# A change to a kernel

A Trainium2 kernel in raw Bass. Each change is traced through the code before it is run; then its result is given, and at the end why.

## The inputs

From the reference program:

~~~python
kernel_name = 'mk_dlrm_tower_d1_rec_r8_28b0a1'
~~~

The reference program's inputs, by name, type and shape:

~~~text
dense_ctx: float32 [1024, 16]
ids: int32 [1024, 39]
tbl_0: float32 [125000, 16]
tbl_1: float32 [125000, 16]
tbl_2: float32 [125000, 16]
tbl_3: float32 [12500, 16]
tbl_4: float32 [12500, 16]
tbl_5: float32 [1250, 16]
tbl_6: float32 [12500, 16]
tbl_7: float32 [12500, 16]
tbl_8: float32 [125000, 16]
tbl_9: float32 [1000, 16]
tbl_10: float32 [1000, 16]
tbl_11: float32 [1000, 16]
tbl_12: float32 [125000, 16]
tbl_13: float32 [12500, 16]
tbl_14: float32 [12500, 16]
tbl_15: float32 [1000, 16]
tbl_16: float32 [125000, 16]
tbl_17: float32 [125000, 16]
tbl_18: float32 [12500, 16]
tbl_19: float32 [1250, 16]
tbl_20: float32 [12500, 16]
tbl_21: float32 [12500, 16]
tbl_22: float32 [125000, 16]
tbl_23: float32 [1250, 16]
tbl_24: float32 [1250, 16]
tbl_25: float32 [12500, 16]
tbl_26: float32 [1000, 16]
tbl_27: float32 [125000, 16]
tbl_28: float32 [12500, 16]
tbl_29: float32 [125000, 16]
tbl_30: float32 [1000, 16]
tbl_31: float32 [12500, 16]
tbl_32: float32 [125000, 16]
tbl_33: float32 [12500, 16]
tbl_34: float32 [1000, 16]
tbl_35: float32 [1250, 16]
tbl_36: float32 [12500, 16]
tbl_37: float32 [1000, 16]
tbl_38: float32 [1250, 16]
W_top1: float32 [208, 512]
b_top1: float32 [512]
W_top2: float32 [512, 256]
b_top2: float32 [256]
W_top3: float32 [256, 1]
L0_rec_W0: float32 [1521, 128]
L0_rec_W1: float32 [2496, 128]
~~~

## The kernel

This version passes the check below.

~~~python
from contextlib import ExitStack
import numpy as np
import concourse.bass as bass
from concourse import mybir
F32 = mybir.dt.float32
F32R = mybir.dt.float32r
BF16 = mybir.dt.bfloat16
I32 = mybir.dt.int32
ALU = mybir.AluOpType
ACT = mybir.ActivationFunctionType
AX = mybir.AxisListType
P = 128
B, FIELDS, D = 1024, 39, 16
L = 128
HID = L // 2
DENSE, H1, H2 = 16, 512, 256
GROUPS = B // P
DT = D // 2
TILE = DT * P
BANK = 512
TILES = 2 * GROUPS
SHIFTS = FIELDS // 2 + 1
PER0 = P // FIELDS
C0 = -(-SHIFTS // PER0)
C1 = -(-FIELDS // 2)
K0 = PER0 * FIELDS
BLOCK = C0 + C1
CHUNKS = TILES * BLOCK
BODY = 2 * BLOCK
FIRST = C0 + BLOCK
BODIES = GROUPS - 1
LAST = FIRST + (BODIES - 1) * BODY
TAIL = FIRST + BODIES * BODY
NZ, NBUF = 6, 9
LOW = ["p" if q % 2 else "v" for q in range(BLOCK)]
LOW_EARLY = "v-"
REP_AHEAD, PROD_AHEAD, HIGH_AHEAD, LOW_AHEAD = 5, 4, 3, 3
Q_HID, Q_SPLIT, Q_SUM, Q_COPIES, Q_TURN, Q_KEEP = C0 - 1, 13, 3, 16, 18, 22
Q_DIRECT = C0 + 3
Q_GATHER = next(q for q in range(Q_SPLIT + 1, BLOCK) if LOW[q + LOW_AHEAD] == "p")
def rows0(c):
    return FIELDS * (min(SHIFTS, PER0 * c + PER0) - PER0 * c)
def place(n):
    k, q = (0, n) if n < C0 else (1 + (n - C0) // BLOCK, (n - C0) % BLOCK)
    if n >= TAIL:
        k, q = 2 * BODIES + 2, n - TAIL + C0
    return (k, 0, q, q) if q < C0 else (k, 1, q - C0, q)
def kind(n):
    return LOW_EARLY[n % len(LOW_EARLY)] if n < FIRST - NBUF else LOW[place(n)[3]]
def counts(wanted):
    out = [0]
    for n in range(CHUNKS):
        out.append(out[-1] + wanted(kind(n)))
    return out
BEFORE = {who: counts(lambda w, who=who: w == who) for who in "vp"}
BEFORE["high"] = counts(lambda w: w != "-")
def through(what, n, T):
    before = BEFORE[what]
    return before[n + 1] + (before[FIRST + BODY] - before[FIRST]) * T
def program(nc, dense_t, ids, tables, w0_a, w0_b, w1, sel0, sel1, eye16, eye32,
            wt1, bt1, wt2, bt2, wt3, y):
    with ExitStack() as ctx:
        def sb(name, shape, dt):
            return ctx.enter_context(nc.sbuf_tensor(name, shape, dt))
        def psum(name, shape, dt):
            return ctx.enter_context(nc.psum_tensor(name, shape, dt))
        def sem(name):
            return ctx.enter_context(nc.semaphore(name))
        w0_sb = sb("w0_sb", [K0, C0, L], F32)
        w0_high, w0_low = sb("w0_high", [K0, C0, L], F32R), sb("w0_low", [K0, C0, L], F32R)
        w1_sb = sb("w1_sb", [P, C1, L], F32)
        w1_high, w1_low = sb("w1_high", [P, C1, L], F32R), sb("w1_low", [P, C1, L], F32R)
        sel0_sb, sel1_sb = sb("sel0_sb", [K0, C0, P], BF16), sb("sel1_sb", [K0, C1, P], BF16)
        eye16_sb, eye32_sb = sb("eye16_sb", [P, P], BF16), sb("eye32_sb", [P, P], F32)
        wt3_sb = sb("wt3_sb", [P, H2 // P], F32)
        bt1_sb, bt2_sb = sb("bt1_sb", [P, H1 // P], F32), sb("bt2_sb", [P, H2 // P], F32)
        ids_sb = sb("ids_sb", [P, FIELDS], I32)
        gathered = sb("gathered", [P, FIELDS, D], F32)
        copies_b = sb("copies_b", [P, D, PER0, FIELDS], F32)
        parts_b = sb("parts_b", [P, D, 3, FIELDS], BF16)
        rest_b = sb("rest_b", [P, D, FIELDS], F32)
        x_copies = sb("x_copies", [P, 2, TILE], F32)
        x_parts = sb("x_parts", [K0, 2, TILE], BF16)
        hidden = sb("hidden", [P, 2, TILE], F32)
        z = sb("z", [P, NZ, TILE], F32)
        z_high, z_low = sb("z_high", [P, NBUF, TILE], F32R), sb("z_low", [P, NBUF, TILE], F32R)
        direct0, cur1 = sb("direct0", [HID, 2, TILE], F32), sb("cur1", [P, 2, TILE], F32)
        top_dir, top_cur = sb("top_dir", [HID + DENSE, B], F32), sb("top_cur", [P, B], F32)
        w0_t = z[0:K0, 0, 0:C0 * L].rearrange("p (c l) -> p c l", c=C0)
        wt1_cur, wt1_dir = x_copies[:, 0, 0:H1], x_copies[0:HID + DENSE, 0, H1:2 * H1]
        wt2_sb = x_copies[:, 1, :].rearrange("p (c n) -> p c n", c=H1 // P)
        mlp1, mlp2 = z[:, 0:H1 // P, :], z[:, H1 // P:H1 // P + H2 // P, :]
        y_sb = hidden[0:1, 0, :]
        acc0, acc1 = psum("acc0", [P, TILE], F32), psum("acc1", [P, TILE], F32)
        rep = psum("rep", [P, 2, TILE], F32)
        weights_in, sel_in, eye_in, top_in = sem("weights_in"), sem("sel_in"), sem("eye_in"), sem("top_in")
        w_summed, w_high_done, w_low_done = sem("w_summed"), sem("w_high_done"), sem("w_low_done")
        ids_in, rows_in = sem("ids_in"), sem("rows_in")
        split_step = sem("split_step")
        parts_ready, copies_ready = sem("parts_ready"), sem("copies_ready")
        parts_turned, copies_turned = sem("parts_turned"), sem("copies_turned")
        parts_kept, copies_kept = sem("parts_kept"), sem("copies_kept")
        rep_done, prod_done, main_done = sem("rep_done"), sem("prod_done"), sem("main_done")
        high_done, low_v_done, low_p_done = sem("high_done"), sem("low_v_done"), sem("low_p_done")
        hid_done, cur1_done = sem("hid_done"), sem("cur1_done")
        direct_summed, cur_summed = sem("direct_summed"), sem("cur_summed")
        mlp_mm, mlp_act, mlp_vec, y_out = sem("mlp_mm"), sem("mlp_act"), sem("mlp_vec"), sem("y_out")
        block = ctx.enter_context(nc.Block())
        def turned_to(k_tile, of):
            if of == "copies":
                return acc1 if k_tile == 1 else acc0
            to = rep[:, k_tile, 0:BANK] if k_tile < 2 else acc0[:, 0:BANK]
            return to.bitcast(BF16)
        @block.sync
        def _(sp):
            sp.dma_start(ids_sb[:, :], ids[0, :, :]).then_inc(ids_in, 16)
            for dst, src in ((w0_sb[:, :, :], w0_a), (w0_t, w0_b), (w1_sb[:, :, :], w1)):
                sp.dma_start(dst, src).then_inc(weights_in, 16)
            for dst, src in ((eye16_sb, eye16), (eye32_sb, eye32)):
                sp.dma_start(dst[:, :], src).then_inc(eye_in, 16)
            for dst, src in ((sel0_sb, sel0), (sel1_sb, sel1)):
                sp.dma_start(dst[:, :, :], src).then_inc(sel_in, 16)
            for dst, src in ((top_dir[HID:, :], dense_t), (wt3_sb[:, :], wt3),
                             (bt1_sb[:, :], bt1), (bt2_sb[:, :], bt2)):
                sp.dma_start(dst, src).then_inc(top_in, 16)
            with sp.Fori(1, GROUPS) as j:
                sp.wait_ge(rows_in, j * (16 * FIELDS))
                sp.dma_start(ids_sb[:, :], ids[bass.ds(j, 1), :, :].rearrange("j p f -> (j p) f"))\
                  .then_inc(ids_in, 16)
            sp.wait_ge(prod_done, TAIL)
            for dst, src in ((wt1_cur, wt1[HID:HID + L, :]), (wt1_dir[0:HID, :], wt1[0:HID, :]),
                             (wt1_dir[HID:, :], wt1[HID + L:, :]), (wt2_sb, wt2)):
                sp.dma_start(dst, src).then_inc(top_in, 16)
            for h in range(2):
                sp.wait_ge(mlp_act, 6 + h + 1)
                sp.dma_start(y[:, h * BANK:(h + 1) * BANK], y_sb[:, h * BANK:(h + 1) * BANK])\
                  .then_inc(y_out, 16)
            sp.wait_ge(y_out, 32)
        @block.gpsimd
        def _(pool):
            def gather(f):
                pool.indirect_dma_start(
                    out=gathered[:, f, :], out_offset=None, in_=tables[f],
                    in_offset=bass.IndirectOffsetOnAxis(ap=ids_sb[:, f:f + 1], axis=0)).then_inc(rows_in, 16)
            def low(n, T):
                pool.wait_ge(high_done, through("high", n, T))
                if n >= NBUF:
                    pool.wait_ge(main_done, n - NBUF + 1 + BODY * T)
                k, layer, c, q = place(n)
                rows, buf = (P if layer else rows0(c)), n % NBUF
                pool.tensor_tensor(z_low[0:rows, buf, :], z[0:rows, n % NZ, :],
                                   z_high[0:rows, buf, :].bitcast(F32), ALU.subtract).then_inc(low_p_done, 1)
            def step(n, T=0):
                k, layer, c, q = place(n)
                group = (k + 3) // 2 if k % 2 and q >= Q_GATHER else (k + 2) // 2
                if k % 2 and q == Q_GATHER and group < GROUPS:
                    pool.wait_ge(parts_ready, group + T)
                    pool.wait_ge(copies_ready, group + T)
                    pool.wait_ge(ids_in, 16 * (group + 1) + 16 * T)
                if n + LOW_AHEAD < CHUNKS and kind(n + LOW_AHEAD) == "p":
                    low(n + LOW_AHEAD, T)
                if group in range(2, GROUPS):
                    at = (q - Q_GATHER) % BLOCK if k % 2 and q >= Q_GATHER else \
                        q + (BLOCK - Q_GATHER if k % 2 == 0 else BODY - Q_GATHER)
                    room = BODY - Q_GATHER + Q_SPLIT
                    for f in range(at * FIELDS // room, min(at + 1, room) * FIELDS // room):
                        gather(f)
            pool.wait_ge(ids_in, 16)
            for f in range(FIELDS):
                gather(f)
            pool.wait_ge(parts_ready, 1)
            pool.wait_ge(copies_ready, 1)
            pool.wait_ge(ids_in, 32)
            for f in range(FIELDS):
                gather(f)
            for n in range(LOW_AHEAD):
                if kind(n) == "p":
                    low(n, 0)
            for n in range(FIRST):
                step(n)
            with pool.Fori(0, BODIES - 2) as T:
                for n in range(FIRST, FIRST + BODY):
                    step(n, T)
            for n in range(LAST - BODY, CHUNKS):
                step(n)
        @block.scalar
        def _(act):
            def copies(j, T=0):
                act.wait_ge(rows_in, 16 * FIELDS * (j + 1) + 16 * FIELDS * T)
                if j >= 1:
                    act.wait_ge(copies_turned, 2 * j + 2 * T)
                nc.scalar.activation(copies_b[:, :, :, :],
                                     gathered[:, :, :].rearrange("p f d -> p d f").unsqueeze(2)
                                     .broadcast_to([P, D, PER0, FIELDS]), ACT.Copy).then_inc(copies_ready, 1)
            def keep_copies(k_tile, T=0):
                act.wait_ge(copies_turned, k_tile + 1 + 2 * T)
                nc.scalar.activation(x_copies[0:K0, k_tile % 2, :], turned_to(k_tile, "copies")[0:K0, :],
                                     ACT.Copy).then_inc(copies_kept, 1)
            def keep_parts(k_tile, T=0):
                act.wait_ge(parts_turned, k_tile + 1 + 2 * T)
                nc.scalar.activation(x_parts[:, k_tile % 2, :], turned_to(k_tile, "parts")[0:K0, :],
                                     ACT.Copy).then_inc(parts_kept, 1)
            def high(n, T=0):
                k, layer, c, q = place(n)
                if kind(n) == "-":
                    return
                act.wait_ge(prod_done, n + 1 + BODY * T)
                if n >= NBUF:
                    act.wait_ge(main_done, n - NBUF + 1 + BODY * T)
                rows, buf = (P if layer else rows0(c)), n % NBUF
                nc.scalar.activation(z_high[0:rows, buf, :], z[0:rows, n % NZ, :], ACT.Copy).then_inc(high_done, 1)
            def keep_layer0(k, n, T):
                act.wait_ge(main_done, n + 1 + BODY * T)
                if k >= 2:
                    act.wait_ge(prod_done, n - Q_HID + BODY * T)
                if k >= 2 and k % 2 == 0:
                    act.wait_ge(direct_summed, k // 2 + T)
                half = k % 2
                nc.scalar.activation(hidden[0:HID, half, :], acc0[0:HID, :], ACT.Relu)
                nc.scalar.activation(hidden[HID:P, half, :], acc0[0:HID, :], ACT.Relu)
                nc.scalar.activation(direct0[:, half, :], acc0[HID:P, :], ACT.Relu).then_inc(hid_done, 1)
            def keep_layer1(k, n, T):
                act.wait_ge(main_done, n + 1 + BODY * T)
                if k >= 3 and (k - 1) % 2 == 0:
                    act.wait_ge(cur_summed, (k - 1) // 2 + T)
                nc.scalar.activation(cur1[:, (k - 1) % 2, :], acc1[:, :], ACT.Relu).then_inc(cur1_done, 1)
            def step(n, T=0):
                k, layer, c, q = place(n)
                if n + HIGH_AHEAD < CHUNKS:
                    high(n + HIGH_AHEAD, T)
                if layer == 0 and q == Q_HID:
                    keep_layer0(k, n, T)
                if k % 2 and q == Q_SPLIT and (k + 1) // 2 < GROUPS:
                    copies((k + 1) // 2, T)
                if 1 <= k < TILES - 1:
                    if q == Q_COPIES:
                        keep_copies(k + 1, T)
                    if q == Q_KEEP:
                        act.wait_ge(rep_done, n - q + BLOCK + BODY * T)
                        keep_parts(k + 1, T)
                if q == BLOCK - 1:
                    keep_layer1(k, n, T)
            act.wait_ge(w_summed, 1)
            nc.scalar.activation(w0_high[:, :, :], w0_sb[:, :, :], ACT.Copy).then_inc(w_high_done, 1)
            act.wait_ge(weights_in, 48)
            nc.scalar.activation(w1_high[:, :, :], w1_sb[:, :, :], ACT.Copy).then_inc(w_high_done, 1)
            copies(0)
            for k_tile in range(2):
                keep_copies(k_tile)
                keep_parts(k_tile)
            for n in range(HIGH_AHEAD):
                high(n)
            for n in range(FIRST):
                step(n)
            with act.Fori(0, BODIES - 1) as T:
                for n in range(FIRST, FIRST + BODY):
                    step(n, T)
            for n in range(LAST, CHUNKS):
                step(n)
            act.wait_ge(top_in, 128)
            for h in range(2):
                cols = slice(h * BANK, (h + 1) * BANK)
                for m in (0, 2):
                    act.wait_ge(mlp_mm, 4 * h + m + 1)
                    src = (acc0, acc1)[m // 2][:, 0:BANK] if h == 0 else rep[:, m // 2, 0:BANK]
                    nc.scalar.activation(mlp1[:, m, cols], src, ACT.Relu, bias=bt1_sb[:, m:m + 1])\
                      .then_inc(mlp_act, 1)
            for h in range(2):
                cols = slice(h * BANK, (h + 1) * BANK)
                act.wait_ge(mlp_mm, 8 + 2 * h + 1)
                nc.scalar.activation(mlp2[:, 0, cols], (acc0, acc1)[h][:, 0:BANK], ACT.Relu,
                                     bias=bt2_sb[:, 0:1]).then_inc(mlp_act, 1)
            for h in range(2):
                act.wait_ge(mlp_mm, 12 + h + 1)
                nc.scalar.activation(y_sb[:, h * BANK:(h + 1) * BANK], rep[0:1, h, 0:BANK], ACT.Copy)\
                  .then_inc(mlp_act, 1)
        @block.vector
        def _(dve):
            def split(j, T=0):
                dve.wait_ge(rows_in, 16 * FIELDS * (j + 1) + 16 * FIELDS * T)
                if j >= 1:
                    dve.wait_ge(parts_turned, 2 * j + 2 * T)
                x = gathered[:, :, :].rearrange("p f d -> p d f")
                nc.vector.tensor_copy(parts_b[:, :, 0, :], x).then_inc(split_step, 1)
                dve.wait_ge(split_step, 3 * j + 1 + 3 * T)
                nc.vector.tensor_tensor(rest_b[:, :, :], x, parts_b[:, :, 0, :], ALU.subtract).then_inc(split_step, 1)
                dve.wait_ge(split_step, 3 * j + 2 + 3 * T)
                nc.vector.tensor_copy(parts_b[:, :, 1, :], rest_b[:, :, :]).then_inc(split_step, 1)
                dve.wait_ge(split_step, 3 * j + 3 + 3 * T)
                nc.vector.tensor_tensor(parts_b[:, :, 2, :], rest_b[:, :, :], parts_b[:, :, 1, :],
                                        ALU.subtract).then_inc(parts_ready, 1)
            def product(n, T=0):
                k, layer, c, q = place(n)
                rows, buf = (P if layer else rows0(c)), n % NBUF
                dve.wait_ge(rep_done, n + 1 + BODY * T)
                if c == 0:
                    dve.wait_ge(*((hid_done, k + 2 * T) if layer else (copies_kept, k + 1 + 2 * T)))
                if n >= NZ:
                    who = kind(n - NZ)
                    if who == "-":
                        dve.wait_ge(main_done, n - NZ + 1 + BODY * T)
                    if who == "p":
                        dve.wait_ge(low_p_done, through("p", n - NZ, T))
                other = hidden[:, (k - 1) % 2, :] if layer else x_copies[0:rows, k % 2, :]
                nc.vector.tensor_tensor(z[0:rows, n % NZ, :], rep[0:rows, n % 2, :], other, ALU.mult)\
                  .then_inc(prod_done, 1)
            def low(n, T=0):
                k, layer, c, q = place(n)
                if kind(n) != "v":
                    return
                dve.wait_ge(high_done, through("high", n, T))
                if n >= NBUF:
                    dve.wait_ge(main_done, n - NBUF + 1 + BODY * T)
                rows, buf = (P if layer else rows0(c)), n % NBUF
                nc.vector.tensor_tensor(z_low[0:rows, buf, :], z[0:rows, n % NZ, :],
                                        z_high[0:rows, buf, :].bitcast(F32), ALU.subtract).then_inc(low_v_done, 1)
            def sum_d(dst, src):
                return nc.vector.tensor_reduce(dst, src.rearrange("p h (d b) -> p b (h d)", b=P), AX.X, ALU.add)
            def sum_direct(j, T=0):
                dve.wait_ge(hid_done, 2 * j + 2 + 2 * T)
                sum_d(top_dir[0:HID, bass.ds(j * P + P * T, P)], direct0[:, :, :]).then_inc(direct_summed, 1)
            def sum_cur(j, T=0):
                dve.wait_ge(cur1_done, 2 * j + 2 + 2 * T)
                sum_d(top_cur[:, bass.ds(j * P + P * T, P)], cur1[:, :, :]).then_inc(cur_summed, 1)
            def step(n, T=0):
                k, layer, c, q = place(n)
                if n + PROD_AHEAD < CHUNKS:
                    product(n + PROD_AHEAD, T)
                if n + LOW_AHEAD < CHUNKS:
                    low(n + LOW_AHEAD, T)
                if k % 2 and q == Q_SPLIT and (k + 1) // 2 < GROUPS:
                    split((k + 1) // 2, T)
                if k % 2 and k >= 3 and q == Q_SUM:
                    sum_cur((k - 3) // 2, T)
                if k % 2 and q == Q_DIRECT:
                    sum_direct((k - 1) // 2, T)
            dve.wait_ge(weights_in, 48)
            nc.vector.tensor_tensor(w0_sb[:, :, :], w0_sb[:, :, :], w0_t, ALU.add).then_inc(w_summed, 1)
            dve.wait_ge(w_high_done, 2)
            nc.vector.tensor_tensor(w0_low[:, :, :], w0_sb[:, :, :], w0_high[:, :, :].bitcast(F32),
                                    ALU.subtract).then_inc(w_low_done, 1)
            nc.vector.tensor_tensor(w1_low[:, :, :], w1_sb[:, :, :], w1_high[:, :, :].bitcast(F32),
                                    ALU.subtract).then_inc(w_low_done, 1)
            split(0)
            for n in range(PROD_AHEAD):
                product(n)
                if n >= PROD_AHEAD - LOW_AHEAD:
                    low(n - PROD_AHEAD + LOW_AHEAD)
            for n in range(FIRST):
                step(n)
            with dve.Fori(0, BODIES - 1) as T:
                for n in range(FIRST, FIRST + BODY):
                    step(n, T)
            for n in range(LAST, CHUNKS):
                step(n)
            sum_cur(GROUPS - 1)
            dve.wait_ge(top_in, 128)
            for h in range(2):
                cols = slice(h * BANK, (h + 1) * BANK)
                for m in (1, 3):
                    dve.wait_ge(mlp_mm, 4 * h + m + 1)
                    src = (acc0, acc1)[m // 2][:, BANK:] if h == 0 else rep[:, m // 2, BANK:]
                    nc.vector.tensor_scalar(mlp1[:, m, cols], src, bt1_sb[:, m:m + 1], 0.0, ALU.add, ALU.max)\
                      .then_inc(mlp_vec, 1)
            for h in range(2):
                cols = slice(h * BANK, (h + 1) * BANK)
                dve.wait_ge(mlp_mm, 8 + 2 * h + 2)
                nc.vector.tensor_scalar(mlp2[:, 1, cols], (acc0, acc1)[h][:, BANK:], bt2_sb[:, 1:2], 0.0,
                                        ALU.add, ALU.max).then_inc(mlp_vec, 1)
        @block.tensor
        def _(pe):
            def turn(k_tile, of, T=0):
                group = k_tile // 2
                src, eye, ready, done = {
                    "copies": (copies_b, eye32_sb, copies_ready, copies_turned),
                    "parts": (parts_b, eye16_sb, parts_ready, parts_turned)}[of]
                pe.wait_ge(ready, group + 1 + T)
                if k_tile >= 2:
                    pe.wait_ge(*((hid_done, k_tile + 2 * T) if of == "copies" else (copies_kept, k_tile + 1 + 2 * T)))
                to = turned_to(k_tile, of)
                for d in range(DT):
                    last = nc.tensor.transpose(to[0:K0, d * P:(d + 1) * P],
                                               src[:, (k_tile % 2) * DT + d, :, :], eye[:, :])
                last.then_inc(done, 1)
            def repeat(n, T=0):
                k, layer, c, q = place(n)
                if layer == 0 and c == 0:
                    pe.wait_ge(parts_kept, k + 1 + 2 * T)
                if n == 1:
                    pe.wait_ge(parts_kept, 2)
                if n >= 2:
                    pe.wait_ge(prod_done, n - 1 + BODY * T)
                sel, half = (sel1_sb, (k - 1) % 2) if layer else (sel0_sb, k % 2)
                for h in range(0, TILE, BANK):
                    last = nc.tensor.matmul(rep[:, n % 2, h:h + BANK], sel[:, c, :],
                                            x_parts[:, half, h:h + BANK], start=True, stop=True)
                last.then_inc(rep_done, 1)
            def weigh(n, T=0):
                k, layer, c, q = place(n)
                rows, buf = (P if layer else rows0(c)), n % NBUF
                if kind(n) == "-":
                    pe.wait_ge(prod_done, n + 1 + BODY * T)
                elif kind(n) == "v":
                    pe.wait_ge(low_v_done, through("v", n, T))
                else:
                    pe.wait_ge(low_p_done, through("p", n, T))
                if c == 0 and layer == 0:
                    pe.wait_ge(parts_kept, max(k + 1, 2) + 2 * T)
                    pe.wait_ge(copies_kept, max(k + 1, 2) + 2 * T)
                    if k >= 1:
                        pe.wait_ge(hid_done, k + 2 * T)
                if c == 0 and layer == 1 and k >= 2:
                    pe.wait_ge(cur1_done, k - 1 + 2 * T)
                acc = acc1 if layer else acc0
                last_c = C1 - 1 if layer else C0 - 1
                if kind(n) == "-":
                    passes = [(w1_sb if layer else w0_sb, z, n % NZ)]
                else:
                    high, low = (w1_high, w1_low) if layer else (w0_high, w0_low)
                    passes = [(high, z_high, buf), (low, z_high, buf), (high, z_low, buf)]
                for i, (w, zz, at) in enumerate(passes):
                    for h in range(0, TILE, BANK):
                        last = nc.tensor.matmul(acc[:, h:h + BANK], w[0:rows, c, :], zz[0:rows, at, h:h + BANK],
                                                start=(c == 0 and i == 0),
                                                stop=(c == last_c and i == len(passes) - 1))
                last.then_inc(main_done, 1)
            def step(n, T=0):
                k, layer, c, q = place(n)
                weigh(n, T)
                if n + REP_AHEAD < CHUNKS:
                    repeat(n + REP_AHEAD, T)
                if 1 <= k < TILES - 1:
                    if q == Q_COPIES - 1:
                        turn(k + 1, "copies", T)
                    if q == Q_TURN:
                        turn(k + 1, "parts", T)
            pe.wait_ge(eye_in, 32)
            pe.wait_ge(sel_in, 32)
            for k_tile in range(2):
                turn(k_tile, "copies")
                turn(k_tile, "parts")
            for n in range(REP_AHEAD):
                if n == 2:
                    break
                repeat(n)
            pe.wait_ge(w_low_done, 2)
            for n in range(2, REP_AHEAD):
                repeat(n)
            for n in range(FIRST):
                step(n)
            with pe.Fori(0, BODIES - 1) as T:
                for n in range(FIRST, FIRST + BODY):
                    step(n, T)
            for n in range(LAST, CHUNKS):
                step(n)
            pe.wait_ge(top_in, 128)
            pe.wait_ge(direct_summed, GROUPS)
            pe.wait_ge(cur_summed, GROUPS)
            for h in range(2):
                cols = slice(h * BANK, (h + 1) * BANK)
                for m in range(H1 // P):
                    space = (acc0, acc1)[m // 2] if h == 0 else rep[:, m // 2, :]
                    out = space[:, (m % 2) * BANK:(m % 2 + 1) * BANK]
                    nc.tensor.matmul(out, wt1_cur[:, m * P:(m + 1) * P], top_cur[:, cols], start=True, stop=False)
                    nc.tensor.matmul(out, wt1_dir[:, m * P:(m + 1) * P], top_dir[:, cols], start=False, stop=True)\
                      .then_inc(mlp_mm, 1)
            for h in range(2):
                cols = slice(h * BANK, (h + 1) * BANK)
                pe.wait_ge(mlp_act, 2 * h + 2)
                pe.wait_ge(mlp_vec, 2 * h + 2)
                for m in range(H2 // P):
                    out = (acc0, acc1)[h][:, m * BANK:(m + 1) * BANK]
                    for c in range(H1 // P):
                        last = nc.tensor.matmul(out, wt2_sb[:, c, m * P:(m + 1) * P], mlp1[:, c, cols],
                                                start=(c == 0), stop=(c == H1 // P - 1))
                    last.then_inc(mlp_mm, 1)
            for h in range(2):
                cols = slice(h * BANK, (h + 1) * BANK)
                pe.wait_ge(mlp_act, 4 + h + 1)
                pe.wait_ge(mlp_vec, 4 + h + 1)
                for c in range(H2 // P):
                    last = nc.tensor.matmul(rep[0:1, h, 0:BANK], wt3_sb[:, c:c + 1], mlp2[:, c, cols],
                                            start=(c == 0), stop=(c == H2 // P - 1))
                last.then_inc(mlp_mm, 1)
def layout():
    shifts = list(range(1, SHIFTS - 1)) + [0, SHIFTS - 1]
    pair_a, pair_b = np.full((K0, C0), FIELDS * FIELDS), np.full((K0, C0), FIELDS * FIELDS)
    sel0, sel1 = np.zeros((3, FIELDS, C0, P)), np.zeros((3, FIELDS, C1, P))
    for at, s in enumerate(shifts):
        c, r = divmod(at, PER0)
        for j in range(FIELDS):
            i = (j + s) % FIELDS
            pair_a[r * FIELDS + j, c] = i * FIELDS + j
            if s:
                pair_b[r * FIELDS + j, c] = j * FIELDS + i
            sel0[:, i, c, r * FIELDS + j] = 1
    for i in range(FIELDS):
        sel1[:, i, i // 2, (i % 2) * HID:(i % 2 + 1) * HID] = 1
    return pair_a, pair_b, sel0.reshape(K0, C0, P), sel1.reshape(K0, C1, P)
def kernel(**inputs):
    import concourse.bacc as bacc
    import ml_dtypes
    from concourse.bass_utils import run_bass_kernel_spmd
    a = {k: np.asarray(v) for k, v in inputs.items()}
    pair_a, pair_b, sel0, sel1 = layout()
    w0 = np.concatenate([a["L0_rec_W0"], np.zeros((1, L), np.float32)])
    w1 = np.concatenate([a["L0_rec_W1"], np.zeros((C1 * P - FIELDS * HID, L), np.float32)])
    arrays = {
        "dense_t": a["dense_ctx"].T,
        "ids": a["ids"].reshape(GROUPS, P, FIELDS),
        **{f"tbl_{f}": a[f"tbl_{f}"] for f in range(FIELDS)},
        "w0_a": w0[pair_a], "w0_b": w0[pair_b],
        "w1": w1.reshape(C1, P, L).transpose(1, 0, 2),
        "sel0": sel0.astype(ml_dtypes.bfloat16), "sel1": sel1.astype(ml_dtypes.bfloat16),
        "eye16": np.eye(P, dtype=ml_dtypes.bfloat16), "eye32": np.eye(P, dtype=np.float32),
        "wt1": a["W_top1"], "bt1": a["b_top1"].reshape(H1 // P, P).T,
        "wt2": a["W_top2"].reshape(H1 // P, P, H2).transpose(1, 0, 2), "bt2": a["b_top2"].reshape(H2 // P, P).T,
        "wt3": a["W_top3"].reshape(H2 // P, P).T,
    }
    arrays = {k: np.ascontiguousarray(v) for k, v in arrays.items()}
    nc = bacc.Bacc("TRN2", target_bir_lowering=False, num_devices=1)
    ap = {k: nc.dram_tensor(k, v.shape, mybir.dt.from_np(v.dtype), kind="ExternalInput").ap()
          for k, v in arrays.items()}
    y = nc.dram_tensor("y", (1, B), F32, kind="ExternalOutput").ap()
    tables = [ap.pop(f"tbl_{f}") for f in range(FIELDS)]
    program(nc, tables=tables, y=y, **ap)
    r = run_bass_kernel_spmd(nc, [arrays], core_ids=[0])
    return r.results[0]["y"].reshape(B, 1)
~~~

## The check

Each version is built for the chip and then run in the instruction-level simulator with its race detector on. The run must end, and the outputs must be finite and agree with the reference within bounds. A version can fail by a data race, a semaphore race, a deadlock, NaN or inf, wrong values, a read of memory that it has not written, or a refusal by the build. The simulator fills memory that was never written with NaN and refuses most reads of bytes that still belong to an earlier tile. The race detector takes semaphore waits and drains, with what follows from them, as order. Queue order serves between TensorE's matmuls and transposes, except in the row-tile case below; on another engine it does not order a compute instruction's write after an earlier compute instruction's read, whatever the distance. It also counts as data races, when nothing orders them, two engines on one PSUM bank and 32-partition quadrant, reads included; two matmuls from different row tiles of one tiling mode into one bank and quadrant; and two Pool instructions in which different Q7 cores both read or both write the same 16 partitions, the cores being counted from each operand's start partition. A wait on an engine's compute instruction covers its earlier compute instructions. Most reads of SBUF or PSUM bytes last written under another tensor's name are refused, padding included.

## Change 1, to the kernel above

~~~diff
--- before.py
+++ after.py
@@ -32,12 +32,13 @@
 LAST = FIRST + (BODIES - 1) * BODY
 TAIL = FIRST + BODIES * BODY
 NZ, NBUF = 6, 9
-LOW = ["p" if q % 2 else "v" for q in range(BLOCK)]
-LOW_EARLY = "v-"
-REP_AHEAD, PROD_AHEAD, HIGH_AHEAD, LOW_AHEAD = 5, 4, 3, 3
-Q_HID, Q_SPLIT, Q_SUM, Q_COPIES, Q_TURN, Q_KEEP = C0 - 1, 13, 3, 16, 18, 22
-Q_DIRECT = C0 + 3
-Q_GATHER = next(q for q in range(Q_SPLIT + 1, BLOCK) if LOW[q + LOW_AHEAD] == "p")
+LOW = list("vpv-vpvv-pvv-pvv-pvv-pvv-pvvpv-vpvv-pvv-pvv-pvv-pvv-pv")
+LOW_EARLY, EARLY = "v-", 18
+REP_AHEAD, PROD_AHEAD, HIGH_AHEAD, LOW_AHEAD = 7, 6, 5, 4
+Q_ROWS, Q_SPLIT, Q_REST, Q_COPIES, Q_TURN = 8, 12, 13, 16, 18
+Q_HID, Q_SUM, Q_KEEP = C0 - 1, 3, BLOCK - 1 - HIGH_AHEAD
+Q_DIRECT = 1
+Q_GATHER = next(q for q in range(Q_REST + 1, BLOCK) if LOW[BLOCK + q + LOW_AHEAD] == "p")
 def rows0(c):
     return FIELDS * (min(SHIFTS, PER0 * c + PER0) - PER0 * c)
 def place(n):
@@ -46,12 +47,16 @@
         k, q = 2 * BODIES + 2, n - TAIL + C0
     return (k, 0, q, q) if q < C0 else (k, 1, q - C0, q)
 def kind(n):
-    return LOW_EARLY[n % len(LOW_EARLY)] if n < FIRST - NBUF else LOW[place(n)[3]]
+    k, layer, c, q = place(n)
+    if n < EARLY:
+        return "v" if c == 0 else LOW_EARLY[n % len(LOW_EARLY)]
+    return LOW[(k % 2) * BLOCK + q]
 def counts(wanted):
     out = [0]
     for n in range(CHUNKS):
         out.append(out[-1] + wanted(kind(n)))
     return out
+assert all(kind(n) != "-" for n in range(CHUNKS) if place(n)[2] == 0)
 BEFORE = {who: counts(lambda w, who=who: w == who) for who in "vp"}
 BEFORE["high"] = counts(lambda w: w != "-")
 def through(what, n, T):
@@ -97,6 +102,7 @@
         w_summed, w_high_done, w_low_done = sem("w_summed"), sem("w_high_done"), sem("w_low_done")
         ids_in, rows_in = sem("ids_in"), sem("rows_in")
         split_step = sem("split_step")
+        first_part = sem("first_part")
         parts_ready, copies_ready = sem("parts_ready"), sem("copies_ready")
         parts_turned, copies_turned = sem("parts_turned"), sem("copies_turned")
         parts_kept, copies_kept = sem("parts_kept"), sem("copies_kept")
@@ -162,7 +168,7 @@
                 if group in range(2, GROUPS):
                     at = (q - Q_GATHER) % BLOCK if k % 2 and q >= Q_GATHER else \
                         q + (BLOCK - Q_GATHER if k % 2 == 0 else BODY - Q_GATHER)
-                    room = BODY - Q_GATHER + Q_SPLIT
+                    room = BODY - Q_GATHER + Q_ROWS
                     for f in range(at * FIELDS // room, min(at + 1, room) * FIELDS // room):
                         gather(f)
             pool.wait_ge(ids_in, 16)
@@ -192,6 +198,10 @@
                 nc.scalar.activation(copies_b[:, :, :, :],
                                      gathered[:, :, :].rearrange("p f d -> p d f").unsqueeze(2)
                                      .broadcast_to([P, D, PER0, FIELDS]), ACT.Copy).then_inc(copies_ready, 1)
+                if j >= 1:
+                    act.wait_ge(parts_turned, 2 * j + 2 * T)
+                nc.scalar.activation(parts_b[:, :, 0, :], gathered[:, :, :].rearrange("p f d -> p d f"),
+                                     ACT.Copy).then_inc(first_part, 1)
             def keep_copies(k_tile, T=0):
                 act.wait_ge(copies_turned, k_tile + 1 + 2 * T)
                 nc.scalar.activation(x_copies[0:K0, k_tile % 2, :], turned_to(k_tile, "copies")[0:K0, :],
@@ -281,12 +291,11 @@
                 if j >= 1:
                     dve.wait_ge(parts_turned, 2 * j + 2 * T)
                 x = gathered[:, :, :].rearrange("p f d -> p d f")
-                nc.vector.tensor_copy(parts_b[:, :, 0, :], x).then_inc(split_step, 1)
-                dve.wait_ge(split_step, 3 * j + 1 + 3 * T)
+                dve.wait_ge(first_part, j + 1 + T)
                 nc.vector.tensor_tensor(rest_b[:, :, :], x, parts_b[:, :, 0, :], ALU.subtract).then_inc(split_step, 1)
-                dve.wait_ge(split_step, 3 * j + 2 + 3 * T)
+                dve.wait_ge(split_step, 2 * j + 1 + 2 * T)
                 nc.vector.tensor_copy(parts_b[:, :, 1, :], rest_b[:, :, :]).then_inc(split_step, 1)
-                dve.wait_ge(split_step, 3 * j + 3 + 3 * T)
+                dve.wait_ge(split_step, 2 * j + 2 + 2 * T)
                 nc.vector.tensor_tensor(parts_b[:, :, 2, :], rest_b[:, :, :], parts_b[:, :, 1, :],
                                         ALU.subtract).then_inc(parts_ready, 1)
             def product(n, T=0):
@@ -328,12 +337,12 @@
                     product(n + PROD_AHEAD, T)
                 if n + LOW_AHEAD < CHUNKS:
                     low(n + LOW_AHEAD, T)
-                if k % 2 and q == Q_SPLIT and (k + 1) // 2 < GROUPS:
+                if k % 2 and q == Q_REST and (k + 1) // 2 < GROUPS:
                     split((k + 1) // 2, T)
                 if k % 2 and k >= 3 and q == Q_SUM:
                     sum_cur((k - 3) // 2, T)
-                if k % 2 and q == Q_DIRECT:
-                    sum_direct((k - 1) // 2, T)
+                if k % 2 == 0 and k >= 2 and (q == Q_DIRECT or n == TAIL):
+                    sum_direct((k - 2) // 2, T)
             dve.wait_ge(weights_in, 48)
             nc.vector.tensor_tensor(w0_sb[:, :, :], w0_sb[:, :, :], w0_t, ALU.add).then_inc(w_summed, 1)
             dve.wait_ge(w_high_done, 2)
@@ -395,15 +404,18 @@
                     last = nc.tensor.matmul(rep[:, n % 2, h:h + BANK], sel[:, c, :],
                                             x_parts[:, half, h:h + BANK], start=True, stop=True)
                 last.then_inc(rep_done, 1)
-            def weigh(n, T=0):
-                k, layer, c, q = place(n)
-                rows, buf = (P if layer else rows0(c)), n % NBUF
+            def multiply(n, w, zz, at, start=False, stop=False):
+                k, layer, c, q = place(n)
+                rows, acc = (P, acc1) if layer else (rows0(c), acc0)
+                for h in range(0, TILE, BANK):
+                    last = nc.tensor.matmul(acc[:, h:h + BANK], w[0:rows, c, :], zz[0:rows, at, h:h + BANK],
+                                            start=start, stop=stop)
+                return last
+            def weigh_high(n, T=0):
+                k, layer, c, q = place(n)
                 if kind(n) == "-":
-                    pe.wait_ge(prod_done, n + 1 + BODY * T)
-                elif kind(n) == "v":
-                    pe.wait_ge(low_v_done, through("v", n, T))
-                else:
-                    pe.wait_ge(low_p_done, through("p", n, T))
+                    return
+                pe.wait_ge(high_done, through("high", n, T))
                 if c == 0 and layer == 0:
                     pe.wait_ge(parts_kept, max(k + 1, 2) + 2 * T)
                     pe.wait_ge(copies_kept, max(k + 1, 2) + 2 * T)
@@ -411,24 +423,27 @@
                         pe.wait_ge(hid_done, k + 2 * T)
                 if c == 0 and layer == 1 and k >= 2:
                     pe.wait_ge(cur1_done, k - 1 + 2 * T)
-                acc = acc1 if layer else acc0
-                last_c = C1 - 1 if layer else C0 - 1
+                high, low = (w1_high, w1_low) if layer else (w0_high, w0_low)
+                multiply(n, high, z_high, n % NBUF, start=(c == 0))
+                multiply(n, low, z_high, n % NBUF)
+            def weigh_rest(n, T=0):
+                k, layer, c, q = place(n)
+                stop = c == (C1 if layer else C0) - 1
                 if kind(n) == "-":
-                    passes = [(w1_sb if layer else w0_sb, z, n % NZ)]
+                    pe.wait_ge(prod_done, n + 1 + BODY * T)
+                    last = multiply(n, w1_sb if layer else w0_sb, z, n % NZ, stop=stop)
                 else:
-                    high, low = (w1_high, w1_low) if layer else (w0_high, w0_low)
-                    passes = [(high, z_high, buf), (low, z_high, buf), (high, z_low, buf)]
-                for i, (w, zz, at) in enumerate(passes):
-                    for h in range(0, TILE, BANK):
-                        last = nc.tensor.matmul(acc[:, h:h + BANK], w[0:rows, c, :], zz[0:rows, at, h:h + BANK],
-                                                start=(c == 0 and i == 0),
-                                                stop=(c == last_c and i == len(passes) - 1))
+                    pe.wait_ge(*((low_v_done, through("v", n, T)) if kind(n) == "v" else
+                                 (low_p_done, through("p", n, T))))
+                    last = multiply(n, w1_high if layer else w0_high, z_low, n % NBUF, stop=stop)
                 last.then_inc(main_done, 1)
             def step(n, T=0):
                 k, layer, c, q = place(n)
-                weigh(n, T)
+                weigh_high(n, T)
                 if n + REP_AHEAD < CHUNKS:
                     repeat(n + REP_AHEAD, T)
+                if n >= 1:
+                    weigh_rest(n - 1, T)
                 if 1 <= k < TILES - 1:
                     if q == Q_COPIES - 1:
                         turn(k + 1, "copies", T)
@@ -453,6 +468,7 @@
                     step(n, T)
             for n in range(LAST, CHUNKS):
                 step(n)
+            weigh_rest(CHUNKS - 1)
             pe.wait_ge(top_in, 128)
             pe.wait_ge(direct_summed, GROUPS)
             pe.wait_ge(cur_summed, GROUPS)
~~~

### Trace

1. The hunks, in order.
 - Constants: LOW becomes a 54-character string indexed by block parity. EARLY is 18. The AHEAD values become 7, 6, 5 and 4, and several Q_ positions move.
 - kind() gets new rules, and an assert covers c == 0.
 - A semaphore first_part is added.
 - The gather room uses Q_ROWS.
 - ScalarE copies() also writes parts_b part 0.
 - The VectorE split() loses that copy, and split_step counts two per group.
 - split moves to Q_REST. sum_direct moves to the next even block, or to TAIL.
 - PE weigh is cut into weigh_high(n) and weigh_rest(n - 1), with repeat(n + 7) between them, plus a final weigh_rest(431).

2. Constants: SHIFTS 20, PER0 3, C0 7, C1 20, K0 117, BLOCK 27, TILES 16, CHUNKS 432, BODY 54, FIRST 34, BODIES 7, LAST 358, TAIL 412. LOW is "vpv-vpv" plus five times "v-pv", which is 27 characters, and that is written twice for 54. The highest index kind() uses is 27 + 26 = 53, in range. Q_GATHER searches q from 14 for a "p" at LOW[31 + q]. q = 17 gives LOW[48], position 21 of the second half, a "p". The search ends before the index can leave the string.

3. Does the assert hold? The c == 0 chunks below 18 are n = 0, 7 and 14, all "v" by rule. Later ones have q = 0 or 7, both "v" in either half. n = 412 is placed at k = 16, q = 7, also "v". The module imports.

4. Kinds at the start: 0 v, 1 -, 2 v, 3 -, 4 v, 5 -, 6 v, 7 v (c == 0), 8 v, 9 -. From 18 on the kinds repeat every 54 chunks, so `through` with its T factor stays valid for every n used in the loops. The smallest is 33, from weigh_rest(34 - 1).

5. New copy of part 0. ScalarE reads `gathered` after `act.wait_ge(rows_in, ...)` and writes parts_b[:, :, 0, :] in bf16 in SBUF, a legal output. Does VectorE read it too soon? `dve.wait_ge(first_part, j + 1 + T)` closes that. Is `gathered` overwritten while ScalarE still reads it? The Pool waits parts_ready, and its producer comes after the first_part wait, so the read is covered. For j >= 1 the overwrite of parts_b waits `parts_turned, 2 * j`, after the transposes of the previous group. The split_step values 2j + 1 and 2j + 2 match the two remaining increments per group.

6. Startup of the deeper pipeline. PE does repeat(0) and repeat(1), waits w_low_done >= 2, then does repeat(2) to repeat(6). The last waits prod_done >= 5. VectorE runs product(0) to product(5). From n = 2 it adds low(0), low(1), low(2) and low(3), of which 0 and 2 are real. low(0) waits high_done >= 1, and high(0) needs only prod_done >= 1. All of this can proceed: product(5) needs rep_done >= 6, and repeat(5) needs prod_done >= 4.

7. z slot reuse at product(6), which overwrites z slot 0. kind(0) is "v", so no direct wait is made. Is the earlier VectorE read by low(0) ordered before the write? product(6) waits rep_done >= 7, and repeat(6) waited for prod_done >= 5, which is product(4). low(0) was issued just before product(3), so that wait covers it. high(0) on ScalarE is covered through low(0)'s own wait. Ordered.

8. PE step(0): weigh_high(0) waits high_done >= 1 and parts_kept and copies_kept >= 2, all met. repeat(7) waits prod_done >= 6, and product(5) gives it. n = 0 has no rest.
 Step(1): kind "-" makes weigh_high return. repeat(8) waits prod_done >= 7, which is product(6), unblocked by repeat(6). Then weigh_rest(0) waits low_v_done >= 1, so main_done becomes 1.

9. PE step(2): weigh_high(2) waits high_done >= 2, met by high(2). Next comes repeat(9): `if n >= 2: pe.wait_ge(prod_done, n - 1 + BODY * T)`, that is prod_done >= 8, which includes product(7). Only after it does PE reach `weigh_rest(n - 1, T)`, here weigh_rest(1).
 Can product(7) finish without weigh_rest(1)? In product(7), n - NZ = 1 and kind(1) is "-", so the code runs `dve.wait_ge(main_done, n - NZ + 1 + BODY * T)`, that is main_done >= 2. main_done is raised only by `last.then_inc(main_done, 1)` in weigh_rest, once per chunk, and stands at 1. The second increment belongs to weigh_rest(1), queued behind repeat(9).
 The cycle is PE at repeat(9) -> product(7) on VectorE -> weigh_rest(1) on PE. No other engine increments prod_done or main_done.

10. Cross-check of that distance against the old code. There step(n) ran weigh(n) and then repeat(n + 5), which needed product(n + 3), and that needed at most main_done of chunk n - 3. Now repeat(n + 7) needs product(n + 5), which needs chunk n - 1 done whenever its kind is "-", and that chunk is finished one line later. The slack is gone, so each "-" chunk would close this cycle.

11. A second place: the boundary between chunks 6 and 7, both in layer 0. weigh_high(7) waits `hid_done, k`, that is 1. keep_layer0(0, 6) waits main_done >= 7, which is weigh_rest(6), and that follows weigh_high(7) in step(7). This is another cycle. At TAIL the same happens with acc1: weigh_high(412) waits cur1_done >= 15, keep_layer1 for k = 15 waits main_done >= 412, and weigh_rest(411) comes later on PE.

12. Could a race be met before step(2)? The rep halves are guarded: repeat(n) waits for product(n - 2), the last reader of its half. acc0 takes its first matmuls after copies_kept and parts_kept reach 2, so ScalarE has finished with it. z_high and z_low slots below NBUF = 9 are fresh. high(5) to high(8) use unused slots. No unordered pair appears. ids and gather for group 1 wait on parts_ready and copies_ready.

13. Weighing: the cycle in step 9 rests on fixed queue orders and semaphore counts, so every schedule stops there, before the faults of step 11. The forecast is a hang, with PE held at repeat(9) and VectorE at product(7).

Verdict before the run: it deadlocks (chance of passing: 2 in 100).

### Result

The version deadlocked.

~~~text
DeadlockException: Deadlock detected!
simulate(): machine quiescent with 45 timeline(s) still parked — deadlock:
  core 0 I-1437: parked on SemWait { wait: SyncWait { sync_type: semaphore, id: 119, ant_name: Some("main_done"), wait_mode: sem_ge_imm, wait_value: Some(2), wait_reg: None }, receive_overhead_ns: 7 }
  core 0 I-2441: parked on SemWait { wait: SyncWait { sync_type: semaphore, id: 118, ant_name: Some("prod_done"), wait_mode: sem_ge_imm, wait_value: Some(8), wait_reg: None }, receive_overhead_ns: 29 }
[cut]
~~~

## Trying a fix

Step 9 found it: `main_done` 2 is product(7)'s wait, `prod_done` 8 repeat(9)'s; the list is cut. weigh_rest(n) belongs in step(n), which mends step 11 too. Q_KEEP repeats the slip: repeat(34), keep_parts(2), high(33), product(33), weigh_rest(27); keep_parts must precede high(33).

~~~diff
--- before.py
+++ after.py
@@ -37,5 +37,5 @@
 REP_AHEAD, PROD_AHEAD, HIGH_AHEAD, LOW_AHEAD = 7, 6, 5, 4
 Q_ROWS, Q_SPLIT, Q_REST, Q_COPIES, Q_TURN = 8, 12, 13, 16, 18
-Q_HID, Q_SUM, Q_KEEP = C0 - 1, 3, BLOCK - 1 - HIGH_AHEAD
+Q_HID, Q_SUM, Q_KEEP = C0 - 1, 3, BLOCK - 2 - HIGH_AHEAD
 Q_DIRECT = 1
 Q_GATHER = next(q for q in range(Q_REST + 1, BLOCK) if LOW[BLOCK + q + LOW_AHEAD] == "p")
@@ -443,6 +443,5 @@
                 if n + REP_AHEAD < CHUNKS:
                     repeat(n + REP_AHEAD, T)
-                if n >= 1:
-                    weigh_rest(n - 1, T)
+                weigh_rest(n, T)
                 if 1 <= k < TILES - 1:
                     if q == Q_COPIES - 1:
@@ -469,5 +468,4 @@
             for n in range(LAST, CHUNKS):
                 step(n)
-            weigh_rest(CHUNKS - 1)
             pe.wait_ge(top_in, 128)
             pe.wait_ge(direct_summed, GROUPS)
~~~

repeat(n + 7) needs at most main_done of chunk n - 1, now issued in the step before; both layer boundaries likewise. With Q_KEEP at 20, keep_parts follows high of q = 25, whose product reuses the slot of q = 19, a "v", and repeat of q = 26 is issued in PE step 19. Each chunk still raises main_done once. The remaining risk is an unordered pair that the hang hid; the slot and buffer waits traced show none. Chance of passing: 88 in 100.

The patched version passed the check.

The run confirms that the patched version passes; it was not run on a chip. The patch cures the fault: each "-" chunk's `main_done` increment is queued before the repeat that needs it. It gives up part of the change, holding the last pass of chunk n - 1 back behind the high passes of chunk n; a repeat still separates a chunk's high passes from its last one. The `Q_KEEP` hunk was not tested alone, so its need follows only from the code.

## Why change 1 failed

PE takes its waits in program order, and `last.then_inc(main_done, 1)` is the only increment, so a wait whose chain leads back to PE needs that increment queued ahead of it. Before change 1, `step(n)` ran whole `weigh(n)` before `repeat(n + REP_AHEAD)`.

The same rule, by the code, reaches through ScalarE. The first repeat of a block waits for `keep_parts`, and ScalarE's own queue must not hold that behind a `high` whose product needs a chunk that PE weighs only after the repeat. With `Q_KEEP` at 21 the `high` in front was that of q = 26, which reuses the slot of q = 20, a "-". Before change 1 no chunk from 25 on was "-", so the slots reused there waited only for the low part.

A chip would hang too (not run): the Trainium skill's page on debugging hangs names unsatisfiable semaphore waits as a cause.

The trace in hindsight. The forecast was right, and step 9 decided it.

Step 4, "From 18 on the kinds repeat every 54 chunks", is false from `TAIL`: `kind(413)` is `LOW[8]`, "-", while `kind(359)` is `LOW[1]`, "p". The loops stay below 412, so its `through` conclusion holds.

Step 10, "each "-" chunk would close this cycle", is false at the end: chunks 425 and 429 are "-", but steps 426 and 430 issue no repeat, as n + 7 is at least 432.

Step 11's further cycles, at chunks 7 and 412, follow from the code but were not run. The patched version has neither, since `weigh_rest(6)` and `weigh_rest(411)` come before `weigh_high(7)` and `weigh_high(412)`. The trace did not name the cycle through `keep_parts` at q = 20, which no run showed either.

Step 12, "ids and gather for group 1 wait on parts_ready and copies_ready", is false for the ids: their reload on the sync queue waits `rows_in`, and only the gathers wait for `parts_ready` and `copies_ready`. The forecast does not rest on it. The failing run reported no race before it stopped, in line with step 12's finding of no race before `step(2)`; the patched version ran with the race detector on and passed, but with another order on PE.

To carry over. When a software pipeline's lead is raised and part of a stage is delayed, recompute for each wait which chunk's increment it needs, and check that this increment is queued before the wait on the same engine, at layer boundaries and along chains through other engines' queues too.
